# Normalization of the conv3 input halves from half 4 on moved from the vector engine to the scalar engine, with the scale-count waits and step order adjusted

A Trainium2 kernel in raw Bass, reviewed for correctness before it was run.

## The reference

~~~python
import numpy as np
import jax
import jax.numpy as jnp
def _softmax(x, axis=-1):
    return jax.nn.softmax(x, axis=axis)
def _gelu(x):
    return jax.nn.gelu(x, approximate=True)
def _silu(x):
    return jax.nn.silu(x)
def _sigmoid(x):
    return jax.nn.sigmoid(x)
def _layernorm(x, axis=-1, eps=1e-05):
    m = jnp.mean(x, axis=axis, keepdims=True)
    v = jnp.var(x, axis=axis, keepdims=True)
    return (x - m) / jnp.sqrt(v + eps)
def _scatter_add(tgt, idx, src, axis=0):
    return tgt.at[idx].add(src)
def _segment_sum(src, seg, n):
    return jax.ops.segment_sum(src, seg, n)
kernel_name = 'mk_conv_preact_d2_conv_nchw32_r2_99e93e'
def setup_inputs(seed: int=0):
    np.random.seed(seed)
    _w = jnp.asarray
    def _rec_inputs():
        import jax
        import jax.numpy as jnp
        _gk = jax.random.key(seed)
        x = -0.000125 + 0.9999 * jax.random.normal(jax.random.fold_in(_gk, 1), (16, 32, 128, 128), jnp.float32)
        return x
    x = _rec_inputs()
    def _L0_conv_setup():
        import jax, jax.numpy as jnp
        import numpy as np
        STRIDE = 1
        PADDING = 1
        key = jax.random.key(seed)
        k1, k2 = jax.random.split(key)
        x = jax.random.normal(k1, (16, 32, 128, 128), dtype=jnp.float32)
        weight = jax.random.normal(k2, (32, 32, 3, 3), dtype=jnp.float32) * 0.05
        threshold = jnp.array([0.04], dtype=jnp.float32)
        return {'x': x, 'weight': weight, 'threshold': threshold}
    _L0_conv_all = _L0_conv_setup()
    _L0_conv_in = {k: v for k, v in _L0_conv_all.items() if k in ('weight', 'threshold')}
    del _L0_conv_all
    def _L1_conv_setup():
        import jax, jax.numpy as jnp
        import numpy as np
        BS, CIN, COUT, H, W, K = (16, 32, 32, 112, 112, 5)
        key = jax.random.key(seed)
        k1, k2 = jax.random.split(key)
        img = jax.random.normal(k1, (BS, CIN, H, W), dtype=jnp.float32)
        kernel = jax.random.uniform(k2, (COUT, CIN, K, K), dtype=jnp.float32, minval=-0.1, maxval=0.1)
        bias = jnp.zeros((COUT,), dtype=jnp.float32)
        return {'img': img, 'kernel': kernel, 'bias': bias}
    _L1_conv_all = _L1_conv_setup()
    _L1_conv_in = {k: v for k, v in _L1_conv_all.items() if k in ('kernel', 'bias')}
    del _L1_conv_all
    return {'x': x, 'L0_conv_weight': _L0_conv_in['weight'], 'L0_conv_threshold': _L0_conv_in['threshold'], 'L1_conv_kernel': _L1_conv_in['kernel'], 'L1_conv_bias': _L1_conv_in['bias']}
def reference(x, L0_conv_weight, L0_conv_threshold, L1_conv_kernel, L1_conv_bias):
    import jax
    import jax.numpy as jnp
    def _L0_conv_ref(x, weight, threshold):
        import jax, jax.numpy as jnp
        import numpy as np
        STRIDE = 1
        PADDING = 1
        out_c = weight.shape[0]
        thr = jnp.maximum(threshold, 0.0)
        score = jnp.sum(jnp.abs(weight), axis=0) / float(out_c)
        mask = (score - thr > 0.0).astype(weight.dtype)
        ratio = jnp.sum(mask) / mask.size
        mask0 = (score > 0.0).astype(weight.dtype)
        mask = jnp.where(ratio <= 0.01, mask0, mask)
        w_masked = weight * mask[None, :, :, :]
        out = jax.lax.conv_general_dilated(x, w_masked, window_strides=(STRIDE, STRIDE), padding=((PADDING, PADDING), (PADDING, PADDING)), dimension_numbers=('NCHW', 'OIHW', 'NCHW'))
        return out
    def _L1_conv_ref(img, kernel, bias):
        import jax, jax.numpy as jnp
        import numpy as np
        BS, CIN, COUT, H, W, K = (16, 32, 32, 112, 112, 5)
        out_c, in_c, k, _ = kernel.shape
        bs, _, h, w = img.shape
        new_h, new_w = (h + k - 1, w + k - 1)
        pad = (k - 1) // 2
        pimg = jnp.pad(img, ((0, 0), (0, 0), (pad, pad), (pad, pad)))
        kc = k // 2
        idx = np.arange(k)
        kny = (k - 1 - idx - kc) % new_h
        knx = (k - 1 - idx - kc) % new_w
        pkernel = jnp.zeros((out_c, in_c, new_h, new_w), img.dtype)
        pkernel = pkernel.at[:, :, kny[:, None], knx[None, :]].set(kernel)
        X = jnp.fft.fft2(pimg)
        Kf = jnp.fft.fft2(pkernel)
        Y = jnp.einsum('bihw,oihw->bohw', X, Kf)
        y = jnp.fft.ifft2(Y).real
        return y[:, :, pad:new_h - pad, pad:new_w - pad] + bias[None, :, None, None]
    def _gn(v, G=16, eps=1e-05):
        B_, C_, H_, W_ = v.shape
        g = v.reshape(B_, G, C_ // G, H_, W_)
        m = jnp.mean(g, axis=(2, 3, 4), keepdims=True)
        s = jnp.var(g, axis=(2, 3, 4), keepdims=True)
        return ((g - m) / jnp.sqrt(s + eps)).reshape(v.shape)
    def _ln_c(v, eps=1e-06):
        m = jnp.mean(v, axis=1, keepdims=True)
        s = jnp.var(v, axis=1, keepdims=True)
        return (v - m) / jnp.sqrt(s + eps)
    def _ln_t(v, eps=1e-05):
        m = jnp.mean(v, axis=-1, keepdims=True)
        s = jnp.var(v, axis=-1, keepdims=True)
        return (v - m) / jnp.sqrt(s + eps)
    def _to_tokens(v):
        B_, C_, H_, W_ = v.shape
        return v.reshape(B_, C_, H_ * W_).transpose(0, 2, 1)
    def _from_tokens(t, like):
        B_, C_, H_, W_ = like.shape
        return t.transpose(0, 2, 1).reshape(B_, C_, H_, W_)
    x = x + _L0_conv_ref(_gn(x), L0_conv_weight, L0_conv_threshold)
    x = x + _L1_conv_ref(_gn(x), L1_conv_kernel, L1_conv_bias)
    return x
_drawn_inputs = setup_inputs
def setup_inputs(seed=0):
    import zlib
    import numpy as np
    out = dict(_drawn_inputs(seed))
    spreads = {'L1_conv_bias': (0.0, 0.1)}
    factors = {}
    for name, (base, spread) in spreads.items():
        noise = np.random.default_rng([zlib.crc32(name.encode()), seed]).standard_normal(out[name].shape)
        drawn = base * np.exp(spread * noise) if base else spread * noise
        out[name] = jnp.asarray(drawn.astype(out[name].dtype))
    for name, factor in factors.items():
        out[name] = (out[name] * factor).astype(out[name].dtype)
    return out
~~~

## The kernel before

This version passed the check below.

~~~python
from contextlib import ExitStack
import concourse.bass as bass
import concourse.mybir as mybir
F32 = mybir.dt.float32
F16 = mybir.dt.float16
U32 = mybir.dt.uint32
ALU = mybir.AluOpType
ACT = mybir.ActivationFunctionType
AX = mybir.AxisListType
C = 32
Q = 4
P = Q * C
K3, K5 = 3, 5
GROUP = 2
EPS = 1e-5
BANKS = 4
LAG = 3
ALONE = 8
T3, T5 = K3 * K3, K5 * K5
X3_BANK, X5_BANK = 0, 4
X_SLOTS, MID_SLOTS = 2, 5
XB_SLOTS, MB_SLOTS = 6, 3
PIECES = 2
PIX = 2.0 ** 7
WTOP = 2.0 ** 14
def two_blocks(nc, x, w3_dram, thr_dram, w5_dram, bias_dram, mix_dram, out):
    N, _, H, W = x.shape
    HALVES = 2 * N
    STEPS = HALVES + LAG
    PITCH = W + 4
    A = H // (2 * Q * Q)
    R3, R5 = A * Q + K3 - 1, A * Q + K5 - 1
    with ExitStack() as ctx:
        def sbuf(name, shape, dt=F32):
            return ctx.enter_context(nc.sbuf_tensor(name, shape, dt))
        def sem(name):
            return ctx.enter_context(nc.semaphore(name))
        mv_dram = nc.dram_tensor("mv_scratch", (N, P, 2, 2), F32, kind="Internal").ap()
        x_bands = sbuf("x_bands", [P, XB_SLOTS, R3, W])
        mid_bands = sbuf("mid_bands", [P, MB_SLOTS, R5, W])
        x_own = sbuf("x_own", [P, X_SLOTS, BANKS, A * W])
        mid = sbuf("mid", [P, MID_SLOTS, BANKS, A * W])
        conv_out = sbuf("conv_out", [P, BANKS, A * W])
        x3_hi = sbuf("x3_hi", [P, R3, PITCH], F16)
        x3_lo = sbuf("x3_lo", [P, R3, PITCH], F16)
        x5_hi = sbuf("x5_hi", [P, R5, PITCH], F16)
        x5_lo = sbuf("x5_lo", [P, R5, PITCH], F16)
        mix = sbuf("mix", [P, P])
        bn_in = sbuf("bn_in", [P, 2, 2, BANKS, 6])
        bn_out = sbuf("bn_out", [P, 2, BANKS, 6])
        mv = sbuf("mv", [P, 2, 2])
        every_mv = sbuf("every_mv", [P, P, 2, 2])
        deviation = sbuf("deviation", [P, P])
        product = sbuf("product", [P, 2, P])
        sums = sbuf("sums", [P, 2, 2])
        gmean = sbuf("gmean", [P, 2])
        spread = sbuf("spread", [P, 1])
        gvar = sbuf("gvar", [P, 2])
        root = sbuf("root", [P, 2])
        rinv = sbuf("rinv", [P, 2])
        newton = sbuf("newton", [P, 2])
        gscale = sbuf("gscale", [P, 2])
        nbias = sbuf("nbias", [P, 2])
        zeros = sbuf("zeros", [P, 2 * W])
        w3 = sbuf("w3", [P, T3, C])
        w5 = sbuf("w5", [P, T5, C])
        w3n = sbuf("w3n", [P, T3, C])
        s3_hi = sbuf("s3_hi", [P, T3, C], F16)
        s3_lo = sbuf("s3_lo", [P, T3, C], F16)
        s5_hi = sbuf("s5_hi", [P, T5, C], F16)
        s5_lo = sbuf("s5_lo", [P, T5, C], F16)
        thr = sbuf("thr", [P, 1])
        bias = sbuf("bias", [P, 1])
        ones = sbuf("ones", [P, P])
        across = sbuf("across", [P, C])
        turned = sbuf("turned", [P, C])
        total = sbuf("total", [P, 2])
        warm = sbuf("warm", [P, A * W], F16)
        score = sbuf("score", [P, T3])
        mask = sbuf("mask", [P, T3])
        mask0 = sbuf("mask0", [P, T3])
        small = sbuf("small", [P, 8])
        bound = sbuf("bound", [P, 2])
        power = sbuf("power", [P, 2])
        wfac = sbuf("wfac", [P, 2])
        unscale = sbuf("unscale", [P, 2])
        psum = ctx.enter_context(nc.psum_tensor("psum", [P, 8, A * W], F32))
        w3_loaded = sem("w3_loaded")
        w_loaded = sem("w_loaded")
        w5_bounded = sem("w5_bounded")
        wchain = sem("wchain")
        ones_set = sem("ones_set")
        warm_set = sem("warm_set")
        zeroed = sem("zeroed")
        w5_split = sem("w5_split")
        x_bands_in = [sem(f"x_bands_in{n}") for n in range(XB_SLOTS)]
        mid_bands_in = [sem(f"mid_bands_in{n}") for n in range(MB_SLOTS)]
        x_own_in = [sem(f"x_own_in{n}") for n in range(X_SLOTS)]
        out_stored = [sem(f"out_stored{n}") for n in range(MID_SLOTS)]
        x3_hi_go = sem("x3_hi_go")
        x3_lo_go = sem("x3_lo_go")
        bank3_go = sem("bank3_go")
        x5_hi_go = sem("x5_hi_go")
        x5_lo_go = sem("x5_lo_go")
        w3_go = sem("w3_go")
        mean_go = sem("mean_go")
        var_go = sem("var_go")
        c3_whole = sem("c3_whole")
        a5_whole = sem("a5_whole")
        b5_begun = sem("b5_begun")
        b5_whole = sem("b5_whole")
        mean_mixed = sem("mean_mixed")
        var_mixed = sem("var_mixed")
        mv_ready = sem("mv_ready")
        mv_out = sem("mv_out")
        mv_in = sem("mv_in")
        mix_loaded = sem("mix_loaded")
        mid1_moved = sem("mid1_moved")
        hi3_done = sem("hi3_done")
        hi5_done = sem("hi5_done")
        act_scaled = sem("act_scaled")
        scale_known = sem("scale_known")
        zeros_set = sem("zeros_set")
        conv5_out = sem("conv5_out")
        root_ready = sem("root_ready")
        norm1 = sem("norm1")
        norm2 = sem("norm2")
        scaled = sem("scaled")
        mid_made = sem("mid_made")
        bn_x = sem("bn_x")
        bn_mid = sem("bn_mid")
        var_ready = sem("var_ready")
        gstep = sem("gstep")
        out_added = sem("out_added")
        late_out = sem("late_out")
        late_added = sem("late_added")
        def has3(s):
            return 0 <= s < HALVES
        def has5(s):
            return LAG <= s < HALVES + LAG
        def exchanged(s):
            if s == 2:
                return [("x", 2)]
            if not (3 <= s < HALVES and s % 2):
                return []
            return [("mid", s // 2)] + ([("x", (s + 3) // 2)] if (s + 3) // 2 < N else [])
        def exchange_number(s):
            return 1 if s == 2 else s // 2 + 1
        LATE = HALVES - LAG
        HALF_BANKS = BANKS // 2
        def added_before(k, b):
            return BANKS * min(k, LATE) + HALF_BANKS * max(k - LATE, 0) + b
        def column(kind):
            return slice(0, 1) if kind == "x" else slice(1, 2)
        ROOTS = [("x", 0), ("x", 1), ("mid", 0)] + [stat for t in range(HALVES) for stat in exchanged(t)]
        MOVES = Q * Q + 2
        ON_SCALAR = range(1, LAG + 1)
        CLEARED = 4 + XB_SLOTS + 2 * MB_SLOTS
        def quad(q):
            return slice(q * C, (q + 1) * C)
        def own_rows(image, r, j):
            return image.rearrange("c (r i m j) w -> r j c (i m) w", r=2, i=BANKS, j=Q)[r, j]
        def as_rows(t, j, slot, banks=slice(0, BANKS)):
            return t[quad(j), slot, banks, :].rearrange("p i (m w) -> p (i m) w", w=W)
        def band(r, i, halo):
            first = A * Q * (BANKS * r + i) - halo
            return max(first, 0), min(first + A * Q + 2 * halo, H), max(-first, 0)
        def pad_rows(r, halo):
            return (0, slice(0, halo)) if r == 0 else (Q - 1, slice(A * Q + halo, A * Q + 2 * halo))
        def piece(h, i, j):
            first = A * i - (1 if j >= 2 and i else 0)
            last = A * (i + 1) + (1 if j < 2 and i + 1 < BANKS else 0)
            top = 2 + j + A * (first - A * i)
            return (mid_bands[quad(i), h % MB_SLOTS, top:top + A * (last - first - 1) + 1:A, :],
                    as_rows(mid, j, h % MID_SLOTS)[:, first:last, :])
        block = ctx.enter_context(nc.Block())
        @block.sync
        def _(sp):
            def load_own(h):
                for j in range(Q):
                    sp.dma_start(as_rows(x_own, j, h % X_SLOTS), own_rows(x[h // 2], h % 2, j),
                                 ).then_inc(x_own_in[h % X_SLOTS], 16)
            def store_out(k, banks):
                for j in range(Q):
                    sp.dma_start(own_rows(out[k // 2], k % 2, j)[:, A * banks.start:A * banks.stop, :],
                                 as_rows(mid, j, k % MID_SLOTS, banks)).then_inc(out_stored[k % MID_SLOTS], 16)
            def load_bands(h):
                for i in range(Q):
                    y0, y1, at = band(h % 2, i, 1)
                    sp.dma_start(x_bands[quad(i), h % XB_SLOTS, at:at + y1 - y0, :], x[h // 2][:, y0:y1, :],
                                 ).then_inc(x_bands_in[h % XB_SLOTS], 16)
            def move_mid(h):
                sp.wait_ge(mid_made, PIECES * (h + 1))
                for i in range(Q):
                    for j in range(Q):
                        to, rows = piece(h, i, j)
                        sp.dma_start(to, rows).then_inc(mid_bands_in[h % MB_SLOTS], 16)
            def move_edges(n, source, to):
                sp.wait_ge(mid_made, PIECES * (2 * n + source + 1))
                for e in range(2):
                    if source < to:
                        sp.dma_start(mid_bands[quad(0), (2 * n + 1) % MB_SLOTS, e, :],
                                     mid[quad(2 + e), 2 * n % MID_SLOTS, BANKS - 1, (A - 1) * W:A * W],
                                     ).then_inc(mid_bands_in[(2 * n + 1) % MB_SLOTS], 16)
                    else:
                        sp.dma_start(mid_bands[quad(Q - 1), 2 * n % MB_SLOTS, 2 + A * Q + e, :],
                                     mid[quad(e), (2 * n + 1) % MID_SLOTS, 0, 0:W],
                                     ).then_inc(mid_bands_in[2 * n % MB_SLOTS], 16)
            for q in range(Q):
                sp.dma_start(w3[quad(q), :, :], w3_dram.rearrange("i a b o -> i (a b) o")).then_inc(w3_loaded, 16)
            sp.dma_start(thr[:, :], thr_dram.rearrange("(a o) -> a o", a=1).to_broadcast([P, 1])).then_inc(w3_loaded, 16)
            load_bands(0)
            load_bands(1)
            sp.dma_start(mix[:, :], mix_dram).then_inc(mix_loaded, 16)
            load_bands(2)
            load_bands(3)
            load_own(0)
            for q in range(Q):
                sp.dma_start(w5[quad(q), :, :], w5_dram.rearrange("i a b o -> i (a b) o")).then_inc(w_loaded, 16)
                sp.dma_start(bias[quad(q), :], bias_dram.rearrange("(o a) -> o a", a=1)).then_inc(w_loaded, 16)
            load_own(1)
            load_bands(4)
            move_mid(0)
            load_own(2)
            load_bands(5)
            move_edges(0, 1, 0)
            load_own(3)
            move_edges(0, 0, 1)
            load_bands(6)
            load_bands(7)
            move_mid(2)
            load_own(4)
            load_bands(8)
            for s in range(LAG, STEPS + 1):
                if has5(s - 1):
                    k = s - 1 - LAG
                    if k < LATE:
                        sp.wait_ge(out_added, BANKS * (k + 1))
                        store_out(k, slice(0, BANKS))
                    else:
                        sp.wait_ge(late_added, k - LATE + 1)
                        store_out(k, slice(HALF_BANKS, BANKS))
                        sp.wait_ge(out_added, added_before(k, HALF_BANKS))
                        store_out(k, slice(0, HALF_BANKS))
                if has3(s + XB_SLOTS):
                    sp.wait_ge(norm1, s + 2)
                    load_bands(s + XB_SLOTS)
                if has3(s):
                    if s % 2:
                        move_edges(s // 2, 1, 0)
                        move_edges(s // 2, 0, 1)
                    move_mid(s)
                    if has3(s + X_SLOTS):
                        load_own(s + X_SLOTS)
            for n in range(MID_SLOTS):
                sp.wait_ge(out_stored[n], 16 * Q * sum(1 if k < LATE else 2 for k in range(n, HALVES, MID_SLOTS)))
        @block.gpsimd
        def _(pool):
            for t in (x3_hi, x3_lo, x5_hi, x5_lo):
                nc.gpsimd.memset(t[:, :, 0:2], 0.0)
                nc.gpsimd.memset(t[:, :, PITCH - 2:PITCH], 0.0).then_inc(zeroed, 1)
            cleared = 4
            for n in range(XB_SLOTS):
                pool.wait_ge(zeroed, cleared)
                q, at = pad_rows(n % 2, 1)
                nc.gpsimd.memset(x_bands[quad(q), n, at, :], 0.0).then_inc(zeroed, 1)
                cleared += 1
            for n in range(MB_SLOTS):
                for r in range(2):
                    pool.wait_ge(zeroed, cleared)
                    q, at = pad_rows(r, 2)
                    nc.gpsimd.memset(mid_bands[quad(q), n, at, :], 0.0).then_inc(zeroed, 1)
                    cleared += 1
            pool.wait_ge(zeroed, CLEARED)
            pool.wait_ge(w5_bounded, 1)
            nc.gpsimd.tensor_scalar(w5[:, :, :], w5[:, :, :], wfac[:, 1:2], None, ALU.mult).then_inc(w5_split, 1)
            pool.wait_ge(w5_split, 1)
            nc.gpsimd.tensor_copy(s5_hi[:, :, :], w5[:, :, :]).then_inc(w5_split, 1)
            pool.wait_ge(w5_split, 2)
            nc.gpsimd.tensor_tensor(s5_lo[:, :, :], w5[:, :, :], s5_hi[:, :, :], ALU.subtract).then_inc(w5_split, 1)
            pool.wait_ge(mid_made, PIECES * 2)
            for i in range(Q):
                for j in range(Q):
                    to, rows = piece(1, i, j)
                    pool.dma_start(to, rows).then_inc(mid1_moved, 16)
            def add_out(k, b):
                pool.wait_ge(conv5_out, added_before(k, b + 1))
                m = mid[:, k % MID_SLOTS, b, :]
                nc.gpsimd.tensor_tensor(m, m, conv_out[:, b, :], ALU.add).then_inc(out_added, 1)
            for k in range(HALVES):
                for b in range(BANKS if k < LATE else HALF_BANKS):
                    add_out(k, b)
        @block.scalar
        def _(act):
            def take_root(stat):
                act.wait_ge(var_ready, ROOTS.index(stat) + 1)
                at = column(stat[0])
                nc.scalar.activation(root[:, at], gvar[:, at], ACT.Sqrt).then_inc(root_ready, 1)
            def high3(h):
                act.wait_ge(norm1, h + 1)
                if h:
                    act.wait_ge(c3_whole, h)
                nc.scalar.activation(x3_hi[:, :, 2:2 + W], x_bands[:, h % XB_SLOTS, :, :], ACT.Copy).then_inc(hi3_done, 1)
                act.drain().then_inc(x3_hi_go, 1)
            def high5(k):
                act.wait_ge(norm2, k + 1)
                if k:
                    act.wait_ge(b5_begun, k)
                nc.scalar.activation(x5_hi[:, :, 2:2 + W], mid_bands[:, k % MB_SLOTS, :, :], ACT.Copy).then_inc(hi5_done, 1)
            def scale_by(which, v):
                nonlocal by_scalar
                by_scalar += 1
                at = slice(which, which + 1)
                nc.scalar.activation(v, v, ACT.Identity, bias=nbias[:, at], scale=gscale[:, at]).then_inc(act_scaled, 1)
                act.wait_ge(act_scaled, by_scalar)
            def normalize3(h):
                act.wait_ge(scale_known, 1 if h < 2 else 2)
                act.wait_ge(x_bands_in[h % XB_SLOTS], 16 * Q * (h // XB_SLOTS + 1))
                act.wait_ge(bn_x, BANKS * (h + 1))
                scale_by(0, x_bands[:, h % XB_SLOTS, :, :])
                q, at = pad_rows(h % 2, 1)
                nc.scalar.activation(x_bands[quad(q), h % XB_SLOTS, at, :],
                                     zeros[quad(q), 0:W].rearrange("p (a w) -> p a w", w=W), ACT.Copy).then_inc(norm1, 1)
            def normalize5(k):
                n = k % MB_SLOTS
                act.wait_ge(scale_known, 3 + k // 2)
                act.wait_ge(mid_bands_in[n], 16 * (MOVES * (k // MB_SLOTS + 1) - (Q * Q if n == 1 else 0)))
                if k == 1:
                    act.wait_ge(mid1_moved, 16 * Q * Q)
                scale_by(1, mid_bands[:, n, :, :])
                q, at = pad_rows(k % 2, 2)
                nc.scalar.activation(mid_bands[quad(q), n, at, :],
                                     zeros[quad(q), :].rearrange("p (a w) -> p a w", w=W), ACT.Copy).then_inc(norm2, 1)
            def take_conv5(k, b):
                act.wait_ge(b5_whole, k + 1)
                if k:
                    act.wait_ge(out_added, added_before(k - 1, b + 1))
                nc.scalar.activation(conv_out[:, b, :], psum[:, X5_BANK + b, :], ACT.Identity,
                                     bias=bias[:, 0:1], scale=unscale[:, 1:2]).then_inc(conv5_out, 1)
            def spread_stats(s):
                e = exchange_number(s)
                act.wait_ge(mv_ready, e)
                act.dma_start(mv_dram[e - 1], mv[:, :, :]).then_inc(mv_out, 16)
            def gather_stats(s):
                e = exchange_number(s)
                act.wait_ge(mv_out, 16 * e)
                act.dma_start(every_mv[:, :, :, :].rearrange("p q k v -> p (q k v)"),
                              mv_dram[e - 1:e].rearrange("a q k v -> a (q k v)").to_broadcast([P, 4 * P]),
                              ).then_inc(mv_in, 16)
            by_scalar = 0
            act.wait_ge(zeros_set, 1)
            take_root(("x", 0))
            high3(0)
            normalize3(1)
            for s in range(STEPS + 1):
                gathered = exchanged(s - 1)
                if has5(s - 1):
                    k = s - 1 - LAG
                    for b in range(BANKS if k < LATE else HALF_BANKS):
                        take_conv5(k, b)
                if s > HALVES:
                    act.wait_ge(late_out, s - HALVES)
                if has5(s):
                    act.drain().then_inc(x5_hi_go, 1)
                if s == LAG:
                    spread_stats(s - 1)
                if gathered:
                    gather_stats(s - 1)
                    take_root(gathered[0])
                if s == 0:
                    high3(1)
                    take_root(("x", 1))
                    normalize3(2)
                elif s == 1:
                    high3(2)
                    normalize3(3)
                elif s == 2:
                    high3(3)
                    take_root(("mid", 0))
                    normalize5(0)
                    high5(0)
                else:
                    if has5(s + 1):
                        normalize5(s + 1 - LAG)
                    if has3(s + 1):
                        high3(s + 1)
                    if has5(s + 1):
                        high5(s + 1 - LAG)
                if len(gathered) > 1:
                    take_root(gathered[1])
                if exchanged(s) and s >= LAG:
                    spread_stats(s)
        @block.vector
        def _(dve):
            nc.vector.memset(warm[:, :], 1.0).then_inc(warm_set, 1)
            nc.vector.memset(zeros[:, :], 0.0).then_inc(zeros_set, 1)
            nc.vector.memset(ones[:, :], 1.0).then_inc(ones_set, 1)
            dve.wait_ge(ones_set, 1)
            steps_w = [0]
            steps_g = [0]
            def own_step(ins):
                steps_w[0] += 1
                ins.then_inc(wchain, 1)
                dve.wait_ge(wchain, steps_w[0])
            def stat_step(ins):
                steps_g[0] += 1
                ins.then_inc(gstep, 1)
                dve.wait_ge(gstep, steps_g[0])
            def over_partitions(to, src):
                own_step(nc.vector.tensor_scalar(across[:, :], ones[:, 0:C], src, None, ALU.mult))
                own_step(nc.vector.transpose(turned[:, :], across[:, :]))
                own_step(nc.vector.tensor_reduce(to, turned[:, :], AX.X, ALU.add))
            def largest(w, n):
                own_step(nc.vector.tensor_reduce(bound[:, n:n + 1], w[:, :, :].rearrange("p t o -> p (t o)"), AX.X,
                                                 ALU.max, apply_absolute_value=True))
            def power_of_two(n):
                at = slice(n, n + 1)
                over_partitions(total[:, at], bound[:, at])
                own_step(nc.vector.tensor_scalar(power[:, at], total[:, at], 2.0 ** -100, None, ALU.max))
                own_step(nc.vector.tensor_scalar(power[:, at].bitcast(U32), power[:, at].bitcast(U32), 0x7F800000, None,
                                                 ALU.bitwise_and))
                own_step(nc.vector.reciprocal(wfac[:, at], power[:, at]))
                own_step(nc.vector.tensor_scalar(wfac[:, at], wfac[:, at], WTOP, None, ALU.mult))
                own_step(nc.vector.tensor_scalar(unscale[:, at], power[:, at], 1.0 / (WTOP * PIX), None, ALU.mult))
            def split_w3():
                own_step(nc.vector.tensor_scalar(w3n[:, :, :], w3n[:, :, :], wfac[:, 0:1], None, ALU.mult))
                own_step(nc.vector.tensor_copy(s3_hi[:, :, :], w3n[:, :, :]))
                nc.vector.tensor_tensor(s3_lo[:, :, :], w3n[:, :, :], s3_hi[:, :, :], ALU.subtract).then_inc(w3_go, 1)
            def setup3():
                dve.wait_ge(w3_loaded, 16 * (Q + 1))
                own_step(nc.vector.tensor_reduce(score[:, :], w3[:, :, :], AX.X, ALU.add,
                                                 apply_absolute_value=True))
                own_step(nc.vector.tensor_scalar(small[:, 0:1], thr[:, :], 0.0, None, ALU.max))
                own_step(nc.vector.tensor_scalar(mask[:, :], score[:, :], 1.0 / C, small[:, 0:1], ALU.mult, ALU.subtract))
                own_step(nc.vector.tensor_scalar(mask[:, :], mask[:, :], 0.0, None, ALU.is_gt))
                own_step(nc.vector.tensor_scalar(mask0[:, :], score[:, :], 1.0 / C, 0.0, ALU.mult, ALU.is_gt))
                own_step(nc.vector.tensor_reduce(small[:, 1:2], mask[:, :], AX.X, ALU.add))
                over_partitions(small[:, 3:4], small[:, 1:2])
                own_step(nc.vector.tensor_scalar(small[:, 2:3], small[:, 3:4], 1.0 / (C * T3), 0.01,
                                                 ALU.mult, ALU.is_le))
                own_step(nc.vector.scalar_tensor_tensor(mask[:, :], mask0[:, :], small[:, 2:3], mask[:, :], ALU.mult, ALU.max))
                for t in range(T3):
                    ins = nc.vector.tensor_scalar(w3n[:, t, :], w3[:, t, :], mask[:, t:t + 1], None, ALU.mult)
                own_step(ins)
                largest(w3n, 0)
                power_of_two(0)
                split_w3()
            def stats_in(h, banks):
                dve.wait_ge(x_bands_in[h % XB_SLOTS], 16 * Q * (h // XB_SLOTS + 1))
                for b in banks:
                    rows = x_bands[:, h % XB_SLOTS, 1 + A * b:1 + A * (b + 1), :]
                    nc.vector.bn_stats(bn_in[:, h // 2 % 2, h % 2, b, :], rows.rearrange("p a w -> p (a w)")).then_inc(bn_x, 1)
            def aggregate(kind, n, told=None):
                if kind == "x":
                    dve.wait_ge(bn_x, BANKS * 2 * (n + 1))
                    src = bn_in[:, n % 2, :, :, :]
                else:
                    dve.wait_ge(bn_mid, BANKS * 2 * (n + 1))
                    src = bn_out[:, :, :, :]
                ins = nc.vector.bn_aggr(mv[:, 0 if kind == "x" else 1, :], src.rearrange("p r b k -> p (r b k)"))
                if told is not None:
                    ins.then_inc(told, 1)
            def mean_of(stat):
                at, number = column(stat[0]), ROOTS.index(stat)
                dve.wait_ge(mean_mixed, number + 1)
                stat_step(nc.vector.tensor_copy(gmean[:, at], psum[:, X5_BANK, 0:1]))
                stat_step(nc.vector.tensor_tensor(spread[:, :], mv[:, at.start, 0:1], gmean[:, at], ALU.subtract))
                stat_step(nc.vector.tensor_tensor(spread[:, :], spread[:, :], spread[:, :], ALU.mult))
                nc.vector.tensor_tensor(spread[:, :], spread[:, :], mv[:, at.start, 1:2], ALU.add).then_inc(var_go, 1)
            def variance_of(stat):
                dve.wait_ge(var_mixed, ROOTS.index(stat) + 1)
                nc.vector.tensor_scalar(gvar[:, column(stat[0])], psum[:, X5_BANK, 1:2], EPS, None, ALU.add).then_inc(var_ready, 1)
            def group_stats(stat):
                at = column(stat[0])
                means, variances = every_mv[:, :, at.start, 0], every_mv[:, :, at.start, 1]
                nc.vector.scalar_tensor_tensor(product[:, 0, :], variances, 1.0, mix[:, :], ALU.mult, ALU.mult,
                                               accum_out=sums[:, 0, at])
                stat_step(nc.vector.scalar_tensor_tensor(product[:, 1, :], means, 1.0, mix[:, :], ALU.mult, ALU.mult,
                                                         accum_out=gmean[:, at]))
                stat_step(nc.vector.scalar_tensor_tensor(deviation[:, :], means, gmean[:, at], mix[:, :],
                                                         ALU.subtract, ALU.mult))
                stat_step(nc.vector.scalar_tensor_tensor(product[:, 0, :], deviation[:, :], float(Q * GROUP), deviation[:, :],
                                                         ALU.mult, ALU.mult, accum_out=sums[:, 1, at]))
                nc.vector.scalar_tensor_tensor(gvar[:, at], sums[:, 0, at], EPS, sums[:, 1, at],
                                               ALU.add, ALU.add).then_inc(var_ready, 1)
            def scale_of(stat):
                at = column(stat[0])
                dve.wait_ge(root_ready, ROOTS.index(stat) + 1)
                stat_step(nc.vector.reciprocal(rinv[:, at], root[:, at]))
                stat_step(nc.vector.tensor_tensor(newton[:, at], gvar[:, at], rinv[:, at], ALU.mult))
                stat_step(nc.vector.tensor_tensor(newton[:, at], newton[:, at], rinv[:, at], ALU.mult))
                stat_step(nc.vector.tensor_scalar(newton[:, at], newton[:, at], -0.5, 1.5, ALU.mult, ALU.add))
                stat_step(nc.vector.scalar_tensor_tensor(gscale[:, at], rinv[:, at], PIX, newton[:, at],
                                                         ALU.mult, ALU.mult))
                if stat[0] == "mid" or stat[1] < 2:
                    nc.vector.scalar_tensor_tensor(nbias[:, at], gmean[:, at], -1.0, gscale[:, at],
                                                   ALU.mult, ALU.mult).then_inc(scale_known, 1)
            def normalize3(h):
                dve.wait_ge(x_bands_in[h % XB_SLOTS], 16 * Q * (h // XB_SLOTS + 1))
                v = x_bands[:, h % XB_SLOTS, :, :]
                nc.vector.tensor_scalar(v, v, gmean[:, 0:1], gscale[:, 0:1], ALU.subtract, ALU.mult).then_inc(scaled, 1)
                dve.wait_ge(scaled, h + 1 - (len(ON_SCALAR) if h else 0))
                q, at = pad_rows(h % 2, 1)
                nc.vector.memset(x_bands[quad(q), h % XB_SLOTS, at, :], 0.0).then_inc(norm1, 1)
            def low3(h):
                dve.wait_ge(hi3_done, h + 1)
                if h:
                    dve.wait_ge(c3_whole, h)
                nc.vector.tensor_tensor(x3_lo[:, :, 2:2 + W], x_bands[:, h % XB_SLOTS, :, :], x3_hi[:, :, 2:2 + W],
                                        ALU.subtract).then_inc(x3_lo_go, 1)
            def low5(k):
                dve.wait_ge(hi5_done, k + 1)
                if k:
                    dve.wait_ge(b5_whole, k)
                nc.vector.tensor_tensor(x5_lo[:, :, 2:2 + W], mid_bands[:, k % MB_SLOTS, :, :], x5_hi[:, :, 2:2 + W],
                                        ALU.subtract).then_inc(x5_lo_go, 1)
            def take_conv3(h):
                if h >= MID_SLOTS:
                    dve.wait_ge(out_stored[h % MID_SLOTS], 16 * Q * (h // MID_SLOTS))
                dve.wait_ge(x_own_in[h % X_SLOTS], 16 * Q * (h // X_SLOTS + 1))
                dve.wait_ge(c3_whole, h + 1)
                each = BANKS // PIECES
                for p in range(PIECES):
                    at = slice(each * p, each * (p + 1))
                    nc.vector.scalar_tensor_tensor(mid[:, h % MID_SLOTS, at, :],
                                                   psum[:, X3_BANK + at.start:X3_BANK + at.stop, :], unscale[:, 0:1],
                                                   x_own[:, h % X_SLOTS, at, :], ALU.mult, ALU.add).then_inc(mid_made, 1)
                dve.drain().then_inc(bank3_go, 1)
            def stats_out(h):
                for b in range(BANKS):
                    dve.wait_ge(mid_made, PIECES * h + b * PIECES // BANKS + 1)
                    nc.vector.bn_stats(bn_out[:, h % 2, b, :], mid[:, h % MID_SLOTS, b, :]).then_inc(bn_mid, 1)
            def take_late(k):
                dve.wait_ge(b5_whole, k + 1)
                if k == LATE:
                    dve.wait_ge(out_added, BANKS * LATE)
                else:
                    dve.wait_ge(late_added, k - LATE)
                at = slice(HALF_BANKS, BANKS)
                nc.vector.tensor_scalar(conv_out[:, at, :], psum[:, X5_BANK + at.start:X5_BANK + at.stop, :],
                                        unscale[:, 1:2], bias[:, 0:1], ALU.mult, ALU.add).then_inc(late_out, 1)
            def add_late(k):
                dve.wait_ge(late_out, k - LATE + 1)
                m = mid[:, k % MID_SLOTS, HALF_BANKS:BANKS, :]
                nc.vector.tensor_tensor(m, m, conv_out[:, HALF_BANKS:BANKS, :], ALU.add).then_inc(late_added, 1)
            setup3()
            stats_in(0, range(BANKS))
            stats_in(1, range(BANKS))
            aggregate("x", 0, mean_go)
            mean_of(("x", 0))
            variance_of(("x", 0))
            scale_of(("x", 0))
            dve.wait_ge(zeroed, CLEARED)
            normalize3(0)
            dve.drain().then_inc(bank3_go, 1)
            stats_in(2, range(BANKS))
            low3(0)
            stats_in(3, range(BANKS))
            aggregate("x", 1, mean_go)
            take_conv3(0)
            mean_of(("x", 1))
            low3(1)
            variance_of(("x", 1))
            scale_of(("x", 1))
            take_conv3(1)
            stats_out(0)
            low3(2)
            stats_out(1)
            aggregate("mid", 0, mean_go)
            dve.wait_ge(w_loaded, 16 * 2 * Q)
            largest(w5, 1)
            power_of_two(1)
            nc.vector.drain().then_inc(w5_bounded, 1)
            mean_of(("mid", 0))
            take_conv3(2)
            variance_of(("mid", 0))
            scale_of(("mid", 0))
            low3(LAG)
            stats_in(4, range(BANKS))
            stats_in(5, range(BANKS))
            aggregate("x", 2, mv_ready)
            low5(0)
            stats_out(2)
            dve.wait_ge(mix_loaded, 16)
            dve.wait_ge(mv_in, 16)
            group_stats(("x", 2))
            scale_of(("x", 2))
            normalize3(LAG + 1)
            stats_in(6, range(BANKS))
            take_conv3(LAG)
            stats_out(LAG)
            stats_in(7, range(BANKS))
            aggregate("mid", LAG // 2)
            aggregate("x", (LAG + 3) // 2, mv_ready)
            stats_in(8, range(BANKS))
            for s in range(LAG + 1, STEPS):
                gathered = exchanged(s - 1)
                if s > HALVES:
                    take_late(s - 1 - LAG)
                low5(s - LAG)
                if s > HALVES:
                    add_late(s - 1 - LAG)
                if has3(s):
                    low3(s)
                if gathered:
                    dve.wait_ge(mv_in, 16 * exchange_number(s - 1))
                    group_stats(gathered[0])
                    scale_of(gathered[0])
                if has3(s + 1):
                    normalize3(s + 1)
                if len(gathered) > 1:
                    group_stats(gathered[1])
                if has3(s + 5):
                    stats_in(s + 5, range(BANKS))
                if len(gathered) > 1:
                    scale_of(gathered[1])
                if has3(s):
                    take_conv3(s)
                    stats_out(s)
                if exchanged(s):
                    aggregate("mid", s // 2, None if len(exchanged(s)) > 1 else mv_ready)
                    if len(exchanged(s)) > 1:
                        aggregate("x", (s + 3) // 2, mv_ready)
            take_late(HALVES - 1)
            add_late(HALVES - 1)
        @block.tensor
        def _(pe):
            def pairs(w, src, k, bank, start=False, every=None):
                for dx in range(k):
                    x0 = 2 - k // 2 + dx
                    for dy in range(1, k):
                        at = dx * k + k - 1 - dy
                        for i in range(Q):
                            for J in range(2):
                                top = 2 * J + dy
                                ins = nc.tensor.matmul(
                                    psum[2 * C * J:2 * C * (J + 1), bank + i, :].rearrange("p (a w) -> p a w", a=A),
                                    w[quad(i), at:at + 2, :].rearrange("p t o -> p (t o)"),
                                    src[quad(i), top:top + A * (A - 1) + 1:A, x0:x0 + W],
                                    start=start and dx == 0 and dy == 1, stop=True, skip_group_check=True,
                                    tile_position=(i * C, 2 * C * J))
                    if dx == 1 and every is not None:
                        pe.nop().then_inc(every, -1)
                return ins
            def singles(w, src, k, bank, start=False):
                for dx in range(k):
                    x0 = 2 - k // 2 + dx
                    for i in range(Q):
                        for j in range(Q):
                            dy = 0 if j % 2 == 0 else k - 1
                            at = dx * k + k - 1 - dy
                            ins = nc.tensor.matmul(
                                psum[quad(j), bank + i, :].rearrange("p (a w) -> p a w", a=A), w[quad(i), at, :],
                                src[quad(i), j + dy:j + dy + A * (A - 1) + 1:A, x0:x0 + W],
                                start=start and dx == 0, stop=True, skip_group_check=True, tile_position=(i * C, j * C))
                return ins
            def high_image3():
                pe.wait_ge(bank3_go, 1)
                pe.wait_ge(x3_hi_go, 1)
                pairs(s3_hi, x3_hi, K3, X3_BANK, start=True, every=x3_hi_go)
                pairs(s3_lo, x3_hi, K3, X3_BANK, every=bank3_go)
                singles(s3_hi, x3_hi, K3, X3_BANK)
                singles(s3_lo, x3_hi, K3, X3_BANK)
            def low_image3():
                pe.wait_ge(x3_lo_go, 1)
                pairs(s3_hi, x3_lo, K3, X3_BANK, every=x3_lo_go)
                singles(s3_hi, x3_lo, K3, X3_BANK).then_inc(c3_whole, 1)
            def high_image5():
                pe.wait_ge(x5_hi_go, 1)
                singles(s5_hi, x5_hi, K5, X5_BANK, start=True)
                singles(s5_lo, x5_hi, K5, X5_BANK)
                pairs(s5_hi, x5_hi, K5, X5_BANK, every=x5_hi_go)
                pairs(s5_lo, x5_hi, K5, X5_BANK).then_inc(a5_whole, 1)
            def low_image5(step):
                pe.wait_ge(x5_lo_go, 1)
                singles(s5_hi, x5_lo, K5, X5_BANK).then_inc(b5_begun, 1)
                pe.reg_add(step, step, 1)
                pairs(s5_hi, x5_lo, K5, X5_BANK, every=x5_lo_go).then_inc(b5_whole, 1)
            def mix_mean(stat):
                pe.wait_ge(mean_go, ROOTS.index(stat) + 1)
                nc.tensor.matmul(psum[:, X5_BANK, 0:1], mix[:, :], mv[:, column(stat[0]).start, 0:1], start=True, stop=True,
                                 ).then_inc(mean_mixed, 1)
            def mix_variance(stat):
                pe.wait_ge(var_go, ROOTS.index(stat) + 1)
                nc.tensor.matmul(psum[:, X5_BANK, 1:2], mix[:, :], spread[:, 0:1], start=True, stop=True,
                                 ).then_inc(var_mixed, 1)
            def keep_warm(n):
                for _ in range(n):
                    nc.tensor.matmul(psum[:, X5_BANK + 3, :], warm[:, 0:P], warm[:, :], start=True, stop=True)
            pe.wait_ge(warm_set, 1)
            pe.wait_ge(mix_loaded, 16)
            mix_mean(("x", 0))
            mix_variance(("x", 0))
            keep_warm(16)
            pe.wait_ge(w3_go, 1)
            only = [pe.engine]
            step = pe.alloc_register("step")
            pe.reg_mov(step, 0)
            pe.br("lead_high")
            with nc.body("lead_high", valid_engines=only):
                high_image3()
                pe.br_eq(step, 1, on_true="lead_variance", on_false="lead_low")
            with nc.body("lead_variance", valid_engines=only):
                mix_variance(("x", 1))
                pe.br("lead_low")
            with nc.body("lead_low", valid_engines=only):
                low_image3()
                pe.reg_add(step, step, 1)
                pe.br_eq(step, 1, on_true="lead_mean", on_false="lead_later")
            with nc.body("lead_mean", valid_engines=only):
                mix_mean(("x", 1))
                keep_warm(4)
                pe.br("lead_high")
            with nc.body("lead_later", valid_engines=only):
                pe.br_lt(step, LAG, on_true="lead_warm", on_false="lead_mid")
            with nc.body("lead_warm", valid_engines=only):
                keep_warm(8)
                pe.br("lead_high")
            with nc.body("lead_mid", valid_engines=only):
                mix_mean(("mid", 0))
                mix_variance(("mid", 0))
                keep_warm(6)
            nc.switch_bb("lead_end")
            pe.wait_ge(w5_split, 3)
            pe.addr_align(256, offset=0, max_nops=0)
            pe.br("whole_step")
            with nc.body("whole_step", valid_engines=only):
                hint = pe.mark_branch_hint_location()
                high_image3()
                high_image5()
                low_image3()
                low_image5(step)
                pe.br_lt(step, HALVES, on_true="whole_step", on_false="before_last").branch_hint(hint)
            with nc.body("before_last", valid_engines=only):
                pe.br("last_steps")
            with nc.body("last_steps", valid_engines=only):
                high_image5()
                low_image5(step)
                pe.br_lt(step, STEPS, on_true="last_steps", on_false="all_done")
            nc.switch_bb("all_done")
_INS = ["x", "L0_conv_weight", "L0_conv_threshold", "L1_conv_kernel", "L1_conv_bias"]
def kernel(**inputs):
    import numpy as np
    import concourse.bacc as bacc
    from concourse.bass_utils import run_bass_kernel_spmd as run
    nc = bacc.Bacc("TRN2", target_bir_lowering=False, num_devices=1)
    arrays, args = {}, []
    for name in _INS:
        a = np.ascontiguousarray(inputs[name])
        if a.ndim == 4 and a.shape[2] in (K3, K5):
            a = np.ascontiguousarray(a.transpose(1, 3, 2, 0)[:, :, ::-1, :])
        arrays[name + "_dram"] = a
        args.append(nc.dram_tensor(name + "_dram", a.shape, mybir.dt.from_np(a.dtype), kind="ExternalInput").ap())
    group = (np.arange(P) % C) // GROUP
    mix = (group[:, None] == group[None, :]).astype(np.float32) / (Q * GROUP)
    arrays["mix_dram"] = mix
    args.append(nc.dram_tensor("mix_dram", mix.shape, F32, kind="ExternalInput").ap())
    shape = arrays["x_dram"].shape
    args.append(nc.dram_tensor("out_dram", shape, F32, kind="ExternalOutput").ap())
    two_blocks(nc, *args)
    return run(nc, [arrays], core_ids=[0]).results[0]["out_dram"]
~~~

## The change

The change relieves the vector engine of the whole-band normalization before the 3x3 convolution. Only half 0 stays there, as `first_normalize3`. Every later half is scaled on the scalar engine by an Identity activation with `gscale` and `nbias`, so `nbias` and `scale_known` are now produced for every group statistic and waits are numbered through `ROOTS`. A new vector wait on `norm1` keeps the next image's scale from replacing the current one while the scalar engine still reads it.

~~~diff
--- before.py
+++ after.py
@@ -153,9 +153,8 @@
         def column(kind):
             return slice(0, 1) if kind == "x" else slice(1, 2)
         ROOTS = [("x", 0), ("x", 1), ("mid", 0)] + [stat for t in range(HALVES) for stat in exchanged(t)]
         MOVES = Q * Q + 2
-        ON_SCALAR = range(1, LAG + 1)
         CLEARED = 4 + XB_SLOTS + 2 * MB_SLOTS
         def quad(q):
             return slice(q * C, (q + 1) * C)
         def own_rows(image, r, j):
@@ -313,18 +312,18 @@
                 at = slice(which, which + 1)
                 nc.scalar.activation(v, v, ACT.Identity, bias=nbias[:, at], scale=gscale[:, at]).then_inc(act_scaled, 1)
                 act.wait_ge(act_scaled, by_scalar)
             def normalize3(h):
-                act.wait_ge(scale_known, 1 if h < 2 else 2)
+                act.wait_ge(scale_known, ROOTS.index(("x", h // 2)) + 1)
                 act.wait_ge(x_bands_in[h % XB_SLOTS], 16 * Q * (h // XB_SLOTS + 1))
                 act.wait_ge(bn_x, BANKS * (h + 1))
                 scale_by(0, x_bands[:, h % XB_SLOTS, :, :])
                 q, at = pad_rows(h % 2, 1)
                 nc.scalar.activation(x_bands[quad(q), h % XB_SLOTS, at, :],
                                      zeros[quad(q), 0:W].rearrange("p (a w) -> p a w", w=W), ACT.Copy).then_inc(norm1, 1)
             def normalize5(k):
                 n = k % MB_SLOTS
-                act.wait_ge(scale_known, 3 + k // 2)
+                act.wait_ge(scale_known, ROOTS.index(("mid", k // 2)) + 1)
                 act.wait_ge(mid_bands_in[n], 16 * (MOVES * (k // MB_SLOTS + 1) - (Q * Q if n == 1 else 0)))
                 if k == 1:
                     act.wait_ge(mid1_moved, 16 * Q * Q)
                 scale_by(1, mid_bands[:, n, :, :])
@@ -365,8 +364,13 @@
                 if s == LAG:
                     spread_stats(s - 1)
                 if gathered:
                     gather_stats(s - 1)
+                if s == LAG:
+                    take_root(gathered[0])
+                if s >= LAG and has3(s + 1):
+                    normalize3(s + 1)
+                if gathered and s > LAG:
                     take_root(gathered[0])
                 if s == 0:
                     high3(1)
                     take_root(("x", 1))
@@ -491,16 +495,16 @@
                 stat_step(nc.vector.tensor_tensor(newton[:, at], newton[:, at], rinv[:, at], ALU.mult))
                 stat_step(nc.vector.tensor_scalar(newton[:, at], newton[:, at], -0.5, 1.5, ALU.mult, ALU.add))
                 stat_step(nc.vector.scalar_tensor_tensor(gscale[:, at], rinv[:, at], PIX, newton[:, at],
                                                          ALU.mult, ALU.mult))
-                if stat[0] == "mid" or stat[1] < 2:
-                    nc.vector.scalar_tensor_tensor(nbias[:, at], gmean[:, at], -1.0, gscale[:, at],
-                                                   ALU.mult, ALU.mult).then_inc(scale_known, 1)
-            def normalize3(h):
+                nc.vector.scalar_tensor_tensor(nbias[:, at], gmean[:, at], -1.0, gscale[:, at],
+                                               ALU.mult, ALU.mult).then_inc(scale_known, 1)
+            def first_normalize3():
+                h = 0
                 dve.wait_ge(x_bands_in[h % XB_SLOTS], 16 * Q * (h // XB_SLOTS + 1))
                 v = x_bands[:, h % XB_SLOTS, :, :]
                 nc.vector.tensor_scalar(v, v, gmean[:, 0:1], gscale[:, 0:1], ALU.subtract, ALU.mult).then_inc(scaled, 1)
-                dve.wait_ge(scaled, h + 1 - (len(ON_SCALAR) if h else 0))
+                dve.wait_ge(scaled, 1)
                 q, at = pad_rows(h % 2, 1)
                 nc.vector.memset(x_bands[quad(q), h % XB_SLOTS, at, :], 0.0).then_inc(norm1, 1)
             def low3(h):
                 dve.wait_ge(hi3_done, h + 1)
@@ -550,9 +554,9 @@
             mean_of(("x", 0))
             variance_of(("x", 0))
             scale_of(("x", 0))
             dve.wait_ge(zeroed, CLEARED)
-            normalize3(0)
+            first_normalize3()
             dve.drain().then_inc(bank3_go, 1)
             stats_in(2, range(BANKS))
             low3(0)
             stats_in(3, range(BANKS))
@@ -584,9 +588,8 @@
             dve.wait_ge(mix_loaded, 16)
             dve.wait_ge(mv_in, 16)
             group_stats(("x", 2))
             scale_of(("x", 2))
-            normalize3(LAG + 1)
             stats_in(6, range(BANKS))
             take_conv3(LAG)
             stats_out(LAG)
             stats_in(7, range(BANKS))
@@ -605,15 +608,14 @@
                 if gathered:
                     dve.wait_ge(mv_in, 16 * exchange_number(s - 1))
                     group_stats(gathered[0])
                     scale_of(gathered[0])
-                if has3(s + 1):
-                    normalize3(s + 1)
                 if len(gathered) > 1:
                     group_stats(gathered[1])
                 if has3(s + 5):
                     stats_in(s + 5, range(BANKS))
                 if len(gathered) > 1:
+                    dve.wait_ge(norm1, s + 2)
                     scale_of(gathered[1])
                 if has3(s):
                     take_conv3(s)
                     stats_out(s)
~~~

## The check

The check is the build for the chip, then a run in the instruction-level simulator with its race detector on. The run must end, and the outputs must be finite and agree with the reference within bounds. The ways it can end:

A. it passes
B. a data race: two accesses to the same memory (SBUF, PSUM or DRAM) that nothing orders, a PSUM bank conflict among them
C. a semaphore race: a wait that different increments can meet, or an increment or clear that is not ordered with a wait and can change what the wait sees
D. deadlock or hang: instructions wait on each other for ever, whether the build finds the cycle, the simulator stops, or the run times out
E. NaN or inf turns up in an output or on the way
F. wrong values: finite, but they differ from the reference by more than the check allows
G. a read of memory that was never written or still holds another tile's data, or an access out of bounds
H. the build refuses the kernel: no space, an operand or instruction that the hardware rules do not allow, or a check of the builder such as low-precision accumulation
I. the chip stops the program with an error

## The review, before the run

Sizes: HALVES = 32, LAG = 3, STEPS = 35, XB_SLOTS = 6. In steady state, scalar step s runs `normalize3(s + 1)`. Vector step s runs `low5(s-3)`, `low3(s)`, the group statistics and `take_conv3(s)`.

**Counts of `scale_known`.** `scale_of` now increments on every call. Its order on the vector engine is x0, x1, mid0, x2, mid1, x3 and so on, which is `ROOTS`. Half 4 waits for 4, half 6 for 6, and `normalize5(2)` for mid1 at 5. Safe.

**`gscale`/`nbias` column 0.** At even s, `scale_of(gathered[1])` replaces the values for halves s and s+1. `dve.wait_ge(norm1, s + 2)` covers both. For x2, `low3(LAG)` waits for `hi3_done` 4, which follows normalize3(3). Safe. Column 1 is ordered by `low5` through `hi5_done`, as before.

**Root order.** At s = 3 the scalar engine takes x2's root before normalize3(4). At s = 4 it takes mid1, then x3. `root_ready` follows `ROOTS`. Safe.

**Deadlock.**
- At odd s > 3, normalize3(s+1) needs the x scale made in vector step s-1, whose root is taken at the end of scalar step s-1.
- At even s it needs a scale from vector step s-2, or the lead-in for s = 4.
- `bn_x` for half s+1 was counted about four steps earlier.
- The new `norm1` wait needs only scalar work that does not depend on the `scale_of` behind it.

No cycle found.

**Pads and numerics.** Pad clears reach the scalar engine through `zeroed`, then `norm1`. Six slots keep the parity of the pad rows. Scale-and-bias was already used for halves 1 to 3.

**Reuse of `x_bands`: the place to trust least.** The sync engine refills a slot with `sp.wait_ge(norm1, s + 2)` and then `load_bands(s + XB_SLOTS)`. This writes slot s % 6, whose last reader is `low3(s)` on the vector engine: `x_bands[:, h % XB_SLOTS, :, :]` minus `x3_hi`. Before the change, normalize3(s+1) ran on the vector engine after `low3(s)`, so `norm1` = s+2 also meant that `low3(s)` was over. Now the scalar engine posts that increment, and it must wait for `low3(s)` somewhere for the proof to hold.

Take s = 4, slot 4, refilled by load_bands(10) after `norm1` >= 6. Scalar step 4 passes these waits before posting it:
- take_conv5(0) needs `b5_whole` 1, from tensor step 3.
- gather_stats(3) needs `mv_out` 32, from the aggregate in the vector lead-in.
- normalize3(5) needs `scale_known` 4 (x2), the band load, and `bn_x` 24 from `stats_in(5)`.

All of these come from vector work before low3(4), which is in vector step 4 behind low5(1). take_root(mid1) would have supplied the order, since its `var_ready` comes after low3(4), but it now stands after normalize3.

The sync engine's other waits do not help. `out_added` 4 traces back to tensor step 3. The `mid_made` 8 wait in iteration 3 traces to take_conv3(3), also before low3(4).

s = 5 has the same hole. normalize3(6) needs x3's scale from vector step 4, while low3(5) is in step 5. The pattern repeats through s = 25. s = 3 is safe: low3(3) precedes the x2 statistics, and normalize3(4) waits for their scale.

So the refill DMA's write and the vector read of the same slot are unordered. Timing may keep values intact: take_conv5 plus a 2304-element activation on one side, low5 plus low3 on the other. A detector that works from ordering should still report it. `hi3_done` covers only the scalar reader; no semaphore the sync engine waits on covers the vector reader. A wait on completion of `low3(s)` before the refill would restore the order.

Chances: A 8%, B 85%, C 2%, D 2%, E 0.5%, F 1.5%, G 0.5%, H 0.4%, I 0.1%.

Forecast: B

## The result

The version failed with a data race.

~~~text
RaceCondition: Single-core race (core 0)
WRITE(x_bands) without proper synchronization with prior op READ(x_bands) which is DVE instruction #163, but this WRITE is only synchronized with DVE instructions through #157. The current op is SDMA packets on HWDGE queue of SP (qSPDynamicHW) engines 0,1,2,3,4,5,6,7,8,9,10,11,12,13,14,15 (#138 on engine 0).
Prior Instruction I-2850 : DVE TensorTensor wait:S[c3_whole]>=4 out=[dt.float16@x3_lo_set+2:[[2376, 128], [132, 18], [1, 128]]] in=[dt.float32@x_bands_set+9216:[[13824, 128], [1, 2304]], dt.float16@x3_hi_set+2:[[2376, 128], [132, 18], [1, 128]]] op=AluOpType.subtract  update:S[x3_lo_go]++1
Current Instruction I-200 :  SP DMACopy wait:S[norm1]>=6 out=[dt.float32@x_bands_set+9344:[[13824, 32], [1, 2176]]] in=[dt.float32@x_dram_set+2621440:[[16384, 32], [1, 2176]]] queue=qSPDynamicHW mode=Copy oob_is_err=True cce_op=AluOpType.bypass single_packet=False ant_dge_precooked=True  update:S[x_bands_in4]+=16
~~~

## The repair

A later version passed the same check. Against the failing version:

~~~diff
--- before.py
+++ after.py
@@ -120,6 +120,7 @@
         hi5_done = sem("hi5_done")
         act_scaled = sem("act_scaled")
         scale_known = sem("scale_known")
+        low3_done = sem("low3_done")
         zeros_set = sem("zeros_set")
         conv5_out = sem("conv5_out")
         root_ready = sem("root_ready")
@@ -242,7 +243,7 @@
                         sp.wait_ge(out_added, added_before(k, HALF_BANKS))
                         store_out(k, slice(0, HALF_BANKS))
                 if has3(s + XB_SLOTS):
-                    sp.wait_ge(norm1, s + 2)
+                    sp.wait_ge(low3_done, s + 1)
                     load_bands(s + XB_SLOTS)
                 if has3(s):
                     if s % 2:
@@ -511,7 +512,8 @@
                 if h:
                     dve.wait_ge(c3_whole, h)
                 nc.vector.tensor_tensor(x3_lo[:, :, 2:2 + W], x_bands[:, h % XB_SLOTS, :, :], x3_hi[:, :, 2:2 + W],
-                                        ALU.subtract).then_inc(x3_lo_go, 1)
+                                        ALU.subtract).then_inc(low3_done, 1)
+                dve.drain().then_inc(x3_lo_go, 1)
             def low5(k):
                 dve.wait_ge(hi5_done, k + 1)
                 if k:
~~~

## Which parts matter

Each of these was run through the same check:

- only the part of the repair at lines 123 to 123 (from `zeros_set = sem("zeros_set")`) of the failing version: failed with a data race, as before
- the repair without its part at lines 245 to 245 (from `sp.wait_ge(norm1, s + 2)`) of the failing version: failed with a data race, as before
- the repair without its part at lines 514 to 514 (from `ALU.subtract).then_inc(x3_lo_go, 1)`) of the failing version: deadlocked ("DeadlockException: Deadlock detected! / simulate(): machine quiescent with 23 timeline(s) still parked — deadlock: /   core 0 I-1215: parked on SemWait { wait: SyncWait { sync_type: semaphore, id: 149, ant_name: Some("conv5_out"), wait_mode: sem_ge_imm, wait_value: Some(5), wait_reg: None }, receive_overhead_ns: 35 }")

## Why

The fault is a slot of `x_bands` refilled by DMA under a semaphore that no longer proves its last reader has finished. The readers of slot h % 6 in `low3(h)`'s phase are the scalar copy `high3(h)` and then the vector subtraction in `low3(h)`. The sync engine refills the slot behind `sp.wait_ge(norm1, s + 2)`.

Before the change, from half 4 on, `norm1` reached s + 2 through `normalize3(s + 1)` on the vector engine. In the vector loop that call stood after `low3(s)`, so the count also meant that `low3(s)` was over. The change removes that call. It has the scalar engine post the same count through `if s >= LAG and has3(s + 1):` and `normalize3(s + 1)`. From s = 4 on, nothing on the scalar path to that increment waits for `low3(s)`.

The tool's numbers fit trip s = 4:

- The write waits for `norm1` >= 6, which is s + 2.
- Each slot is 18 × 128 = 2304 elements, so offset 9344 = 4 × 2304 + 128 is slot 4, row 1.
- The DRAM offset 2621440 = 5 × 524288 is image 5, so this is the first DMA of `load_bands(10)`.
- The read starts at 9216, which is slot 4. It waits for `c3_whole` >= 4, so it is `low3(4)`.

The bound #157 fits as well, if only datapath instructions are numbered. The last vector work that the `norm1` increment of scalar step 4 is ordered after is the `aggregate` for x3, whose `mv_ready` feeds the statistics exchange. After it come four `bn_stats` of `stats_in(8)`, then `low5(1)`, then `low3(4)`. That is six instructions, and 163 − 6 = 157.

The load for s = 3 stands earlier in the sync stream and was not reported. There `normalize3(4)` waits for x2's scale, which the vector engine makes after `low3(3)`. By the code, the hole continues for later s up to 25; the run stopped at the first.

The repair has two working parts:

- `low3` now posts `low3_done`, and the sync engine waits for `low3_done` >= s + 1. `low3(s)` itself waits for `hi3_done`, so this covers the scalar reader too.
- The tensor engine's `x3_lo_go` moves to a drain behind the subtraction, so it still follows the write of `x3_lo`.

This cures the fault: the refill is ordered behind its last reader.

The part runs agree. The declaration alone still races. Without the changed sync wait the race remains.

Without the `low3` part, the run deadlocks. The sync engine reaches `low3_done` >= 4 at s = 3, and nothing ever posts it. Later in that stream stand `move_edges(1, 1, 0)` and `move_mid(3)`, which never issue. `normalize5(2)`, in scalar step 4 after `take_conv5(0, ...)`, needs 16 × 18 = 288 on `mid_bands_in[2]` and gets only 256 from `move_mid(2)`. So `conv5_out` stops at 4, and the pool's `add_out(1, 0)` waits for 5, as printed. The message names only that wait; the sync engine as root is traced from the code.

The runs do not settle whether the drain is needed or whether one instruction could carry both increments. They also do not show whether any value was actually corrupted.

## On a chip

It could do harm: the DMA could put raw rows of half 10 into slot 4 while `low3(4)` still reads half 4 there, and `x3_lo` could then be wrong, with nothing in the kernel to report it. The code shows that nothing orders the two, and the Trainium skill's "Trainium Architecture — The Big Picture" calls unsynchronised access by independent engines a real hazard. Whether the timing on a chip would let the write arrive early enough is not shown.

## The review in hindsight

The forecast was right, and it named the slot, both accesses, the trip and the threshold that the tool later printed. The deciding step was to ask what `norm1` = s + 2 used to prove besides normalization: "it must wait for `low3(s)` somewhere for the proof to hold". The review then listed the waits on other engines' work that scalar step 4 passes before the increment, looked at the sync engine's own waits, and found none that comes after `low3(4)`.

It also picked out s = 3 as safe, which agrees with the load of that trip not being reported. Its claim for s = 5 and later follows from the code, but the run stopped at s = 4 and did not test it. The proposed remedy, "A wait on completion of `low3(s)` before the refill", is what the repair does. No real flaw shows.

## What to carry to other kernels

When work moves from one engine to another, list every wait on the semaphores it posts and ask what each wait proved through the old engine's program order. A count that stays numerically right can lose that second meaning, as `norm1` did for the refill of `x_bands`. For the reuse of a buffer, check that the wait covers the completion of every reader; here `low3_done` covers the scalar reader too because `low3` waits for `hi3_done`. Change poster and waiter together: here the waiter without the poster deadlocked, and the poster without the waiter still raced.
